# A change to a kernel

A Trainium2 kernel in raw Bass. Each change is traced through the code before it is run; then its result is given, and at the end why.

## The inputs

From the reference program:

~~~python
kernel_name = 'mk_conv_attn_hybrid_d2_conv_nchw512_r4_2d766f'
~~~

The reference program's inputs, by name, type and shape:

~~~text
x: float32 [8, 128, 16, 16]
L0_conv_w_phi: float32 [64, 128]
L0_conv_w_theta: float32 [64, 128]
L0_conv_w_g: float32 [64, 128]
L0_conv_w_mask: float32 [128, 64]
L1_attn_qkv_w: float32 [384, 128]
L1_attn_proj_w: float32 [128, 128]
L1_attn_proj_b: float32 [128]
L1_ffn_kernel: float32 [128, 128]
L1_ffn_bias: float32 [128]
L1_ffn_input_scale: float32 [1]
L1_ffn_kernel_scale: float32 [1]
L1_ffn_output_grad_scale: float32 [1]
~~~

## The kernel

This version passes the check below.

~~~python
from contextlib import ExitStack
import concourse.bass as bass
from concourse import mybir
F32 = mybir.dt.float32
BF16 = mybir.dt.bfloat16
FP8 = mybir.dt.float8e4
ALU = mybir.AluOpType
ACT = mybir.ActivationFunctionType
AX = mybir.AxisListType
UNITS = 8
C = 128
HALF = 128
TOK = 2 * HALF
INTER = 64
HEADS = 8
PAIRS = HEADS // 2
D = C // HEADS
RADIUS = (4, 8)
KINDS = len(RADIUS)
QW = C // HEADS
KW = QW + 2 * RADIUS[1]
WINDOWS = TOK // QW
BANKS = 2
WB = WINDOWS // BANKS
PAD = RADIUS[1]
PADDED = PAD + TOK + PAD
SCALE = float(D) ** -0.5
NEG = -1.0e37
LN_EPS = 1e-5
E4M3_MAX = 448.0
TINY = 2.0 ** -5
ACT_HEADS = 3
def hybrid_block_kernel(nc, x, w_phi, w_theta, w_g, w_mask, qkv_w, proj_w, proj_b,
                        ffn_kernel, ffn_bias, input_scale, kernel_scale, out):
    ctx = ExitStack()
    with ctx:
        def sb(name, shape, dt=F32):
            return ctx.enter_context(nc.sbuf_tensor(name, shape, dt))
        def sem(name):
            return ctx.enter_context(nc.semaphore(name))
        phi_w = sb("phi_w", [INTER, C])
        theta_w = sb("theta_w", [INTER, C])
        g_w = sb("g_w", [INTER, C])
        mask_w = sb("mask_w", [C, INTER])
        mask_wt = sb("mask_wt", [INTER, C])
        qkv_rows = sb("qkv_rows", [C, 3, C])
        proj_rows = sb("proj_rows", [C, C])
        bilinear_t = sb("bilinear_t", [C, C])
        gmask_t = sb("gmask_t", [C, C])
        qkv_t = sb("qkv_t", [C, 3, C])
        proj_t = sb("proj_t", [C, C])
        proj_bias = sb("proj_bias", [HALF, C])
        ffn_k = sb("ffn_k", [C, C])
        ffn_kc = sb("ffn_kc", [C, C])
        ffn_ks = sb("ffn_ks", [C, C])
        k_half8 = sb("k_half8", [C, C], FP8)
        k_tiny8 = sb("k_tiny8", [C, C], FP8)
        k_tinyhalf8 = sb("k_tinyhalf8", [C, C], FP8)
        k_part = sb("k_part", [C, 2, C])
        kq = sb("kq", [C, C], BF16)
        kq_twice = sb("kq_twice", [C, C], BF16)
        kq_minus = sb("kq_minus", [C, C], BF16)
        bias_raw = sb("bias_raw", [C, 1])
        bias_bf = sb("bias_bf", [C, 1], BF16)
        bias_col = sb("bias_col", [C, 1])
        scales = sb("scales", [C, 2])
        scale_inv = sb("scale_inv", [C, 2])
        scale_prod = sb("scale_prod", [C, 1])
        identity = sb("identity", [C, C])
        head_mask = sb("head_mask", [C, HEADS])
        pair_mask = sb("pair_mask", [C, PAIRS])
        parity_mask = sb("parity_mask", [C, 2])
        query_sel = sb("query_sel", [QW, HEADS, QW], BF16)
        band_mask = sb("band_mask", [QW, WINDOWS, KINDS, KW], BF16)
        minus_half = sb("minus_half", [HALF, 2])
        ln_eps = sb("ln_eps", [HALF, 2])
        x_all = sb("x_all", [C, UNITS, TOK])
        t_all = sb("t_all", [HALF, UNITS, TOK])
        tb_all = sb("tb_all", [HALF, UNITS, TOK])
        out_all = sb("out_all", [C, UNITS, TOK])
        x_cur = sb("x_cur", [C, TOK])
        u_sb = sb("u_sb", [C, TOK])
        col_nmax = sb("col_nmax", [HALF, 1])
        col_sum = sb("col_sum", [HALF, 1])
        col_inv = sb("col_inv", [HALF, 1])
        e_sb = sb("e_sb", [HALF, HALF])
        g_sb = sb("g_sb", [HALF, TOK])
        st1 = sb("st1", [HALF, 2, 6])
        mv1 = sb("mv1", [HALF, 2, 2])
        ve1 = sb("ve1", [HALF, 2])
        rstd1 = sb("rstd1", [HALF, 2])
        z_sb = sb("z_sb", [HALF, TOK])
        zt_sb = sb("zt_sb", [C, TOK])
        qt_sb = sb("qt_sb", [C, TOK])
        q_bd = sb("q_bd", [C, WINDOWS, HEADS, QW])
        k_pad = sb("k_pad", [C, PADDED])
        v_pad = sb("v_pad", [C, PADDED])
        v_win = sb("v_win", [C, WINDOWS, 32])
        v_bd = sb("v_bd", [C, WINDOWS, C])
        row_max = sb("row_max", [C, BANKS, WB, KINDS])
        row_sum = sb("row_sum", [C, BANKS, WB, KINDS])
        row_inv = sb("row_inv", [C, BANKS, WB, KINDS])
        diff = sb("diff", [C, BANKS, WB, KINDS, KW])
        expd = sb("expd", [C, BANKS, WB, KINDS, KW])
        prob2 = sb("prob2", [C, BANKS, WB, KINDS, KW])
        prob = sb("prob", [C, BANKS, WB, KW])
        prob_t = sb("prob_t", [C, BANKS, WB, 32])
        att_even = sb("att_even", [C, WINDOWS, QW])
        att_t = sb("att_t", [C, WINDOWS, QW])
        t2_sb = sb("t2_sb", [HALF, TOK])
        st2 = sb("st2", [HALF, 2, 6])
        mv2 = sb("mv2", [HALF, 2, 2])
        ve2 = sb("ve2", [HALF, 2])
        rstd2 = sb("rstd2", [HALF, 2])
        z2_sb = sb("z2_sb", [HALF, TOK])
        t2b = sb("t2b", [C, TOK])
        y_sb = sb("y_sb", [C, TOK])
        y_tiny = sb("y_tiny", [C, TOK])
        y_half8 = sb("y_half8", [C, TOK], FP8)
        y_tiny8 = sb("y_tiny8", [C, TOK], FP8)
        y_tinyhalf8 = sb("y_tinyhalf8", [C, TOK], FP8)
        bank = [ctx.enter_context(nc.psum_tensor(f"bank{i}", [128, 512], F32)) for i in range(8)]
        ps_u, ps_attn, ps_zt = bank[0][:, 0:TOK], bank[0][:, 0:HALF], bank[0][:, 0:TOK]
        ps_g, ps_t = bank[1][:, 0:TOK], bank[1][:, 0:TOK]
        ps_q, ps_k = bank[2][:, 0:TOK], bank[2][:, TOK:2 * TOK]
        ps_v = bank[3][:, 0:TOK]
        ps_scores = [bank[4 + g][:, :] for g in range(BANKS)]
        ps_pv, ps_z2t, ps_t2t = bank[6][:, :], bank[6][:, 0:TOK], bank[6][:, TOK:2 * TOK]
        ps_proj, ps_ffn = bank[7][:, 0:TOK], bank[7][:, 0:TOK]
        x_first, x_rest = sem("x_first"), sem("x_rest")
        bilinear_in, gmask_in, qkv_in, proj_in = sem("bilinear_in"), sem("gmask_in"), sem("qkv_in"), sem("proj_in")
        ffn_in = sem("ffn_in")
        pool_const = sem("pool_const")
        identity_made, masks_made, heads_made, zeros_made = (
            sem("identity_made"), sem("masks_made"), sem("heads_made"), sem("zeros_made"))
        weight_mm, weight_done = sem("weight_mm"), sem("weight_done")
        quant_step, parity_made, kernel_done = sem("quant_step"), sem("parity_made"), sem("kernel_done")
        x_ready = sem("x_ready")
        u_mm, u_done = sem("u_mm"), sem("u_done")
        attn_mm, g_mm = sem("attn_mm"), sem("g_mm")
        nmax_done, e_done, inv_done, g_done = sem("nmax_done"), sem("e_done"), sem("inv_done"), sem("g_done")
        t_mm, t_kept = sem("t_mm"), sem("t_kept")
        stats1, aggr1, var1, rstd1_done = sem("stats1"), sem("aggr1"), sem("var1"), sem("rstd1_done")
        z_done, zt_mm, zt_done = sem("z_done"), sem("zt_mm"), sem("zt_done")
        qkv_mm, k_done, v_done, q_done = sem("qkv_mm"), sem("k_done"), sem("v_done"), sem("q_done")
        qbd_act, qbd_dve, vwin_done, vbd_done = sem("qbd_act"), sem("qbd_dve"), sem("vwin_done"), sem("vbd_done")
        tb_done = sem("tb_done")
        scores_mm = [sem(f"scores_mm{g}") for g in range(BANKS)]
        max_done = [sem(f"max_done{g}") for g in range(BANKS)]
        diff_done = [sem(f"diff_done{g}") for g in range(BANKS)]
        exp_done = [sem(f"exp_done{g}") for g in range(BANKS)]
        sum_done = [sem(f"sum_done{g}") for g in range(BANKS)]
        rinv_done = [sem(f"rinv_done{g}") for g in range(BANKS)]
        scaled = [sem(f"scaled{g}") for g in range(BANKS)]
        prob_done = [sem(f"prob_done{g}") for g in range(BANKS)]
        probt_done = [sem(f"probt_done{g}") for g in range(BANKS)]
        pv_mm, even_done, att_done = sem("pv_mm"), sem("even_done"), sem("att_done")
        proj_mm, t2_done = sem("proj_mm"), sem("t2_done")
        stats2, aggr2, var2, rstd2_done = sem("stats2"), sem("aggr2"), sem("var2"), sem("rstd2_done")
        z2_done, z2t_mm, t2b_done = sem("z2_done"), sem("z2t_mm"), sem("t2b_done")
        y_done, yhalf_done, ytiny_done = sem("y_done"), sem("yhalf_done"), sem("ytiny_done")
        tiny8_done, ffn_mm, out_done, out_sent = sem("tiny8_done"), sem("ffn_mm"), sem("out_done"), sem("out_sent")
        def wait(engine, s, units):
            if not (isinstance(units, int) and units <= 0):
                engine.wait_ge(s, units)
        def part(engine):
            engine.wait_ge(zeros_made, 1)
        def pipeline(engine, step):
            for k in range(3):
                step(k, True, k >= 1, k >= 2)
            with engine.Fori(3, UNITS - 1) as k:
                step(k, True, True, True)
            step(UNITS - 1, True, True, True)
            step(UNITS, False, True, True)
            step(UNITS + 1, False, False, True)
        block = ctx.enter_context(nc.Block())
        @block.sync
        def _(sp):
            sp.dma_start(x_cur[:, :], x[0]).then_inc(x_first, 16)
            sp.dma_start(g_w[:, :], w_g).then_inc(gmask_in, 16)
            sp.dma_start(mask_w[:, :], w_mask).then_inc(gmask_in, 16)
            sp.dma_start(qkv_rows[:, :, :], qkv_w.rearrange("(t o) c -> o t c", t=3)).then_inc(qkv_in, 16)
            sp.dma_start(x_all[:, 1:UNITS, :], x[1:UNITS].rearrange("u c t -> c u t")).then_inc(x_rest, 16)
            with sp.Fori(0, UNITS) as u:
                sp.wait_ge(out_done, u + 1)
                sp.dma_start(out[u], out_all[:, u, :]).then_inc(out_sent, 16)
            sp.wait_ge(out_sent, 16 * UNITS)
        @block.tensor
        def _(pe):
            mm = nc.tensor.matmul
            pe.wait_ge(bilinear_in, 32)
            mm(bank[0][:, 0:C], theta_w[:, :], phi_w[:, :], start=True, stop=True).then_inc(weight_mm, 1)
            pe.wait_ge(identity_made, 1)
            pe.wait_ge(gmask_in, 32)
            nc.tensor.transpose(bank[1][0:INTER, 0:C], mask_w[:, :], identity[:, :]).then_inc(weight_mm, 1)
            pe.wait_ge(qkv_in, 16)
            for i in range(3):
                nc.tensor.transpose(bank[3][:, i * C:(i + 1) * C], qkv_rows[:, i, :], identity[:, :]).then_inc(weight_mm, 1)
            pe.wait_ge(proj_in, 32)
            nc.tensor.transpose(bank[3][:, 3 * C:4 * C], proj_rows[:, :], identity[:, :]).then_inc(weight_mm, 1)
            pe.wait_ge(weight_done, 2)
            mm(bank[2][:, 0:C], g_w[:, :], mask_wt[:, :], start=True, stop=True).then_inc(weight_mm, 1)
            pe.wait_ge(weight_done, 5)
            pe.wait_ge(masks_made, 1)
            pe.wait_ge(zeros_made, 1)
            def halves(s):
                return slice(s * HALF, (s + 1) * HALF)
            def apply_bilinear(u):
                wait(pe, x_ready, u)
                if isinstance(u, int) and u == 0:
                    pe.wait_ge(x_first, 16)
                mm(ps_u, bilinear_t[:, :], x_cur[:, :], start=True, stop=True).then_inc(u_mm, 1)
            def attention_and_g(u):
                wait(pe, u_done, u + 1)
                for s in range(2):
                    last = mm(ps_attn, x_cur[:, halves(s)], u_sb[:, halves(s)], start=(s == 0), stop=(s == 1))
                last.then_inc(attn_mm, 1)
                for s in range(2):
                    last = mm(ps_g[:, halves(s)], x_cur[:, halves(s)], gmask_t[:, :], start=True, stop=True)
                last.then_inc(g_mm, 1)
            def mix_tokens(u):
                wait(pe, e_done, u + 1)
                wait(pe, g_done, u + 1)
                mm(ps_t, e_sb[:, :], g_sb[:, :], start=True, stop=False)
                for s in range(2):
                    last = mm(ps_t[:, halves(s)], x_cur[:, halves(s)], identity[:, :], start=False, stop=(s == 1))
                last.then_inc(t_mm, 1)
            def turn_z(u):
                wait(pe, z_done, u + 1)
                for s in range(2):
                    last = nc.tensor.transpose(ps_zt[:, halves(s)], z_sb[:, halves(s)], identity[:, :])
                last.then_inc(zt_mm, 1)
            def project_qkv(u):
                wait(pe, zt_done, u + 1)
                wait(pe, v_done, u)
                for i, o in ((1, ps_k), (2, ps_v), (0, ps_q)):
                    last = mm(o, qkv_t[:, i, :], zt_sb[:, :], start=True, stop=True)
                last.then_inc(qkv_mm, 1)
            def scores(u, g):
                if g == 0:
                    wait(pe, qbd_act, u + 1)
                    wait(pe, qbd_dve, u + 1)
                    wait(pe, k_done, u + 1)
                wait(pe, diff_done[g], u)
                mm(ps_scores[g], query_sel[:, :, :].rearrange("p h q -> p (h q)"),
                   band_mask[:, g * WB:(g + 1) * WB, :, :].rearrange("p w k n -> p (w k n)"),
                   start=True, stop=False)
                for w in range(g * WB, (g + 1) * WB):
                    o = ps_scores[g].rearrange("p (w n) -> p w n", w=WB)[:, w - g * WB, :]
                    keys = k_pad[:, w * QW:w * QW + KW].unsqueeze(1).to_broadcast([C, KINDS, KW])
                    last = mm(o, q_bd[:, w, :, :].rearrange("p h q -> p (h q)"), keys,
                              start=False, stop=(w == (g + 1) * WB - 1))
                last.then_inc(scores_mm[g], 1)
            def weigh_values(u):
                wait(pe, vbd_done, u + 1)
                for g in range(BANKS):
                    wait(pe, probt_done[g], u + 1)
                    for w in range(WB):
                        at = g * WB + w
                        last = mm(ps_pv[:, at * 32:(at + 1) * 32], v_bd[:, at, :], prob_t[:, g, w, :],
                                  start=True, stop=True)
                last.then_inc(pv_mm, 1)
            def project(u):
                wait(pe, att_done, u + 1)
                a = att_t[:, :, :].rearrange("p w q -> p (w q)")
                for s in range(2):
                    last = mm(ps_proj[:, halves(s)], a[:, halves(s)], proj_t[:, :], start=True, stop=True)
                last.then_inc(proj_mm, 1)
            def turn_back(u):
                wait(pe, z2_done, u + 1)
                for s in range(2):
                    nc.tensor.transpose(ps_z2t[:, halves(s)], z2_sb[:, halves(s)], identity[:, :])
                for s in range(2):
                    last = nc.tensor.transpose(ps_t2t[:, halves(s)], t2_sb[:, halves(s)], identity[:, :])
                last.then_inc(z2t_mm, 1)
            def feed_forward(u):
                part(pe)
                if isinstance(u, int) and u == 0:
                    pe.wait_ge(kernel_done, 3)
                wait(pe, yhalf_done, u + 1)
                wait(pe, tiny8_done, u + 1)
                mm(ps_ffn, kq_twice[:, :], y_half8[:, :], start=True, stop=False)
                mm(ps_ffn, kq[:, :], y_tiny8[:, :], start=False, stop=False)
                mm(ps_ffn, kq_minus[:, :], y_tinyhalf8[:, :], start=False, stop=True).then_inc(ffn_mm, 1)
            def step(k, a, b, c):
                if a:
                    apply_bilinear(k)
                if b:
                    scores(k - 1, 0)
                if a:
                    attention_and_g(k)
                if b:
                    scores(k - 1, 1)
                if c:
                    weigh_values(k - 2)
                if a:
                    mix_tokens(k)
                if c:
                    project(k - 2)
                if a:
                    turn_z(k)
                if c:
                    turn_back(k - 2)
                if a:
                    project_qkv(k)
                if c:
                    feed_forward(k - 2)
            pipeline(pe, step)
        @block.scalar
        def _(act):
            act.dma_start(theta_w[:, :], w_theta).then_inc(bilinear_in, 16)
            act.dma_start(phi_w[:, :], w_phi).then_inc(bilinear_in, 16)
            act.dma_start(proj_rows[:, :], proj_w).then_inc(proj_in, 16)
            act.dma_start(proj_bias[:, :], proj_b.unsqueeze(0).to_broadcast([HALF, C])).then_inc(proj_in, 16)
            act.dma_start(ffn_k[:, :], ffn_kernel).then_inc(ffn_in, 16)
            act.dma_start(bias_raw[:, :], ffn_bias.unsqueeze(1)).then_inc(ffn_in, 16)
            act.dma_start(scales[:, 0:1], input_scale.unsqueeze(0).to_broadcast([C, 1])).then_inc(ffn_in, 16)
            act.dma_start(scales[:, 1:2], kernel_scale.unsqueeze(0).to_broadcast([C, 1])).then_inc(ffn_in, 16)
            nc.scalar.preload_act_table(ACT.Exp)
            act.wait_ge(weight_mm, 1)
            nc.scalar.copy(bilinear_t[:, :], bank[0][:, 0:C]).then_inc(weight_done, 1)
            act.wait_ge(weight_mm, 2)
            nc.scalar.copy(mask_wt[:, :], bank[1][0:INTER, 0:C]).then_inc(weight_done, 1)
            act.wait_ge(weight_mm, 6)
            nc.scalar.copy(qkv_t[:, :, :].rearrange("p t c -> p (t c)"), bank[3][:, 0:3 * C]).then_inc(weight_done, 1)
            nc.scalar.copy(proj_t[:, :], bank[3][:, 3 * C:4 * C]).then_inc(weight_done, 1)
            act.wait_ge(weight_mm, 7)
            nc.scalar.copy(gmask_t[:, :], bank[2][:, 0:C]).then_inc(weight_done, 1)
            act.wait_ge(heads_made, 1)
            act.wait_ge(parity_made, 1)
            def copy_u(u):
                wait(act, u_mm, u + 1)
                wait(act, attn_mm, u)
                nc.scalar.copy(u_sb[:, :], ps_u).then_inc(u_done, 1)
            def column_exp(u):
                wait(act, nmax_done, u + 1)
                wait(act, t_mm, u)
                nc.scalar.activation(e_sb[:, :], ps_attn, ACT.Exp, bias=col_nmax[:, 0:1], scale=1.0,
                                     accum_out=col_sum[:, 0:1]).then_inc(e_done, 1)
            def scale_g(u):
                wait(act, g_mm, u + 1)
                wait(act, inv_done, u + 1)
                nc.scalar.activation(g_sb[:, :], ps_g, ACT.Copy, scale=col_inv[:, 0:1]).then_inc(g_done, 1)
            def keep_t(u):
                wait(act, t_mm, u + 1)
                nc.scalar.copy(t_all[:, u, :], ps_t).then_inc(t_kept, 1)
            def copy_zt(u):
                wait(act, zt_mm, u + 1)
                nc.scalar.copy(zt_sb[:, :], ps_zt).then_inc(zt_done, 1)
            def copy_qkv(u):
                wait(act, qkv_mm, u + 1)
                wait(act, scores_mm[1], u)
                nc.scalar.copy(k_pad[:, PAD:PAD + TOK], ps_k).then_inc(k_done, 1)
                wait(act, qbd_dve, u)
                nc.scalar.copy(qt_sb[:, :], ps_q).then_inc(q_done, 1)
                for h in range(ACT_HEADS):
                    last = nc.scalar.activation(q_bd[:, :, h, :], ps_q.rearrange("p (w q) -> p w q", q=QW),
                                                ACT.Copy, scale=head_mask[:, h:h + 1])
                last.then_inc(qbd_act, 1)
                wait(act, vwin_done, u)
                nc.scalar.mul(v_pad[:, PAD:PAD + TOK], ps_v, 1.0 / KINDS).then_inc(v_done, 1)
            def band_exp(u, g):
                wait(act, diff_done[g], u + 1)
                wait(act, scaled[g], u)
                wait(act, sum_done[g], u)
                nc.scalar.activation(expd[:, g].rearrange("p w k n -> p (w k n)"),
                                     diff[:, g].rearrange("p w k n -> p (w k n)"),
                                     ACT.Exp, scale=SCALE).then_inc(exp_done[g], 1)
            def pick_even(u):
                wait(act, pv_mm, u + 1)
                wait(act, att_done, u)
                nc.scalar.activation(att_even[:, :, :],
                                     ps_pv.rearrange("p (w e q) -> p w e q", e=2, q=QW)[:, :, 0, :],
                                     ACT.Copy, scale=parity_mask[:, 0:1]).then_inc(even_done, 1)
            def add_bias(u):
                if isinstance(u, int) and u == 0:
                    act.wait_ge(quant_step, 2)
                wait(act, z2t_mm, u + 1)
                wait(act, y_done, u + 1)
                wait(act, out_done, u)
                nc.scalar.activation(t2b[:, :], ps_t2t, ACT.Identity, bias=bias_col[:, 0:1],
                                     scale=1.0).then_inc(t2b_done, 1)
            def tiny_to_fp8(u):
                part(act)
                wait(act, ytiny_done, u + 1)
                wait(act, ffn_mm, u)
                nc.scalar.activation(y_tiny8[:, :], y_tiny[:, :], ACT.Copy, saturate=False)
                nc.scalar.activation(y_tinyhalf8[:, :], y_tiny[:, :], ACT.Copy, scale=0.5,
                                     saturate=False).then_inc(tiny8_done, 1)
            def step(k, a, b, c):
                if a:
                    copy_u(k)
                if b:
                    band_exp(k - 1, 0)
                if a:
                    column_exp(k)
                    scale_g(k)
                if b:
                    band_exp(k - 1, 1)
                if c:
                    pick_even(k - 2)
                if a:
                    keep_t(k)
                    copy_zt(k)
                if c:
                    add_bias(k - 2)
                    tiny_to_fp8(k - 2)
                if a:
                    copy_qkv(k)
            pipeline(act, step)
        @block.vector
        def _(dve):
            v = nc.vector
            dve.wait_ge(heads_made, 1)
            v.tensor_reduce(parity_mask[:, :], head_mask[:, :].rearrange("p (i e) -> p e i", e=2),
                            AX.X, ALU.add).then_inc(parity_made, 1)
            def quantise_kernel():
                dve.wait_ge(ffn_in, 64)
                v.tensor_copy(bias_bf[:, :], bias_raw[:, :]).then_inc(quant_step, 1)
                dve.wait_ge(quant_step, 1)
                v.tensor_copy(bias_col[:, :], bias_bf[:, :]).then_inc(quant_step, 1)
                v.reciprocal(scale_inv[:, :], scales[:, :]).then_inc(quant_step, 1)
                v.tensor_tensor(scale_prod[:, :], scales[:, 0:1], scales[:, 1:2], ALU.mult).then_inc(quant_step, 1)
                dve.wait_ge(quant_step, 4)
                v.tensor_scalar(ffn_ks[:, :], ffn_k[:, :], scale_inv[:, 1:2], E4M3_MAX, ALU.mult, ALU.min).then_inc(quant_step, 1)
                dve.wait_ge(quant_step, 5)
                v.tensor_scalar(k_half8[:, :], ffn_ks[:, :], -E4M3_MAX, 0.5, ALU.max, ALU.mult, saturate=False).then_inc(quant_step, 1)
                v.tensor_scalar(ffn_kc[:, :], ffn_ks[:, :], TINY, -TINY, ALU.min, ALU.max).then_inc(quant_step, 1)
                dve.wait_ge(quant_step, 7)
                v.tensor_scalar(k_tiny8[:, :], ffn_kc[:, :], 1.0, None, ALU.mult, saturate=False).then_inc(quant_step, 1)
                v.tensor_scalar(k_tinyhalf8[:, :], ffn_kc[:, :], 0.5, None, ALU.mult, saturate=False).then_inc(quant_step, 1)
                dve.wait_ge(quant_step, 9)
                v.scalar_tensor_tensor(k_part[:, 0, :], k_tinyhalf8[:, :], -2.0, k_tiny8[:, :],
                                       ALU.mult, ALU.add).then_inc(quant_step, 1)
                dve.wait_ge(quant_step, 10)
                v.scalar_tensor_tensor(k_part[:, 1, :], k_half8[:, :], 2.0, k_part[:, 0, :],
                                       ALU.mult, ALU.add).then_inc(quant_step, 1)
                dve.wait_ge(quant_step, 11)
                v.tensor_copy(kq[:, :], k_part[:, 1, :]).then_inc(kernel_done, 1)
                v.tensor_scalar(kq_twice[:, :], k_part[:, 1, :], 2.0, None, ALU.mult).then_inc(kernel_done, 1)
                v.tensor_scalar(kq_minus[:, :], k_part[:, 1, :], -2.0, None, ALU.mult).then_inc(kernel_done, 1)
            def halves(s):
                return slice(s * HALF, (s + 1) * HALF)
            def column_max(u):
                wait(dve, attn_mm, u + 1)
                v.tensor_reduce(col_nmax[:, :], ps_attn, AX.X, ALU.max, negate=True).then_inc(nmax_done, 1)
            def column_inverse(u):
                wait(dve, e_done, u + 1)
                wait(dve, g_done, u)
                v.reciprocal(col_inv[:, :], col_sum[:, :]).then_inc(inv_done, 1)
            def stats_first(u):
                wait(dve, t_kept, u + 1)
                v.bn_stats(st1[:, 0, :], t_all[:, u, halves(0)])
                v.bn_stats(st1[:, 1, :], t_all[:, u, halves(1)]).then_inc(stats1, 1)
                part(dve)
                wait(dve, stats1, u + 1)
                v.bn_aggr(mv1[:, 0, :], st1[:, 0, :])
                v.bn_aggr(mv1[:, 1, :], st1[:, 1, :]).then_inc(aggr1, 1)
            def norm_first(u):
                wait(dve, rstd1_done, u + 1)
                wait(dve, zt_mm, u)
                for s in range(2):
                    last = v.tensor_scalar(z_sb[:, halves(s)], t_all[:, u, halves(s)], mv1[:, s, 0:1],
                                           rstd1[:, s:s + 1], ALU.subtract, ALU.mult)
                last.then_inc(z_done, 1)
            def spread_heads(u):
                wait(dve, q_done, u + 1)
                wait(dve, scores_mm[1], u)
                for h in range(ACT_HEADS, HEADS):
                    last = v.tensor_scalar(q_bd[:, :, h, :], qt_sb[:, :].rearrange("p (w q) -> p w q", q=QW),
                                           head_mask[:, h:h + 1], None, ALU.mult)
                last.then_inc(qbd_dve, 1)
            def window_values(u):
                wait(dve, v_done, u + 1)
                wait(dve, vbd_done, u)
                windows = bass.AP(v_pad, 0, [[PADDED, C], [QW, WINDOWS], [1, KW]])
                v.transpose(v_win[:, :, :], windows).then_inc(vwin_done, 1)
            def subtract_max(u, g):
                wait(dve, scores_mm[g], u + 1)
                s = ps_scores[g].rearrange("p (w k n) -> p w k n", w=WB, k=KINDS)
                v.tensor_reduce(row_max[:, g], s, AX.X, ALU.max).then_inc(max_done[g], 1)
                wait(dve, max_done[g], u + 1)
                wait(dve, exp_done[g], u)
                v.tensor_tensor(diff[:, g], s, row_max[:, g].unsqueeze(3).to_broadcast([C, WB, KINDS, KW]),
                                ALU.subtract).then_inc(diff_done[g], 1)
            def row_sums(u, g):
                wait(dve, exp_done[g], u + 1)
                v.tensor_reduce(row_sum[:, g], expd[:, g], AX.X, ALU.add).then_inc(sum_done[g], 1)
                wait(dve, sum_done[g], u + 1)
                wait(dve, scaled[g], u)
                v.reciprocal(row_inv[:, g], row_sum[:, g]).then_inc(rinv_done[g], 1)
            def turn_probs(u, g):
                wait(dve, prob_done[g], u + 1)
                wait(dve, pv_mm, u)
                v.transpose(prob_t[:, g].rearrange("p w n -> p (w n)"),
                            prob[:, g].rearrange("p w n -> p (w n)")).then_inc(probt_done[g], 1)
            def pick_odd(u):
                wait(dve, even_done, u + 1)
                wait(dve, proj_mm, u)
                v.scalar_tensor_tensor(att_t[:, :, :], ps_pv.rearrange("p (w e q) -> p w e q", e=2, q=QW)[:, :, 1, :],
                                       parity_mask[:, 1:2], att_even[:, :, :], ALU.mult, ALU.add).then_inc(att_done, 1)
            def residual(u):
                wait(dve, proj_mm, u + 1)
                wait(dve, tb_done, u + 1)
                wait(dve, z2t_mm, u)
                v.tensor_tensor(t2_sb[:, :], ps_proj, tb_all[:, u, :], ALU.add).then_inc(t2_done, 1)
            def stats_second(u):
                wait(dve, t2_done, u + 1)
                v.bn_stats(st2[:, 0, :], t2_sb[:, halves(0)])
                v.bn_stats(st2[:, 1, :], t2_sb[:, halves(1)]).then_inc(stats2, 1)
                part(dve)
                wait(dve, stats2, u + 1)
                v.bn_aggr(mv2[:, 0, :], st2[:, 0, :])
                v.bn_aggr(mv2[:, 1, :], st2[:, 1, :]).then_inc(aggr2, 1)
            def norm_second(u):
                wait(dve, rstd2_done, u + 1)
                for s in range(2):
                    last = v.tensor_scalar(z2_sb[:, halves(s)], t2_sb[:, halves(s)], mv2[:, s, 0:1],
                                           rstd2[:, s:s + 1], ALU.subtract, ALU.mult)
                last.then_inc(z2_done, 1)
            def quantise(u):
                wait(dve, z2t_mm, u + 1)
                wait(dve, tiny8_done, u)
                wait(dve, ffn_mm, u)
                v.tensor_scalar(y_sb[:, :], ps_z2t, scale_inv[:, 0:1], E4M3_MAX, ALU.mult, ALU.min).then_inc(y_done, 1)
                wait(dve, y_done, u + 1)
                v.tensor_scalar(y_tiny[:, :], y_sb[:, :], TINY, -TINY, ALU.min, ALU.max).then_inc(ytiny_done, 1)
                v.tensor_scalar(y_half8[:, :], y_sb[:, :], -E4M3_MAX, 0.5, ALU.max, ALU.mult,
                                saturate=False).then_inc(yhalf_done, 1)
            def result(u):
                wait(dve, ffn_mm, u + 1)
                wait(dve, t2b_done, u + 1)
                v.scalar_tensor_tensor(out_all[:, u, :], ps_ffn, scale_prod[:, 0:1], t2b[:, :],
                                       ALU.mult, ALU.add).then_inc(out_done, 1)
            def step(k, a, b, c):
                if b:
                    subtract_max(k - 1, 0)
                if a:
                    column_max(k)
                    column_inverse(k)
                if b:
                    subtract_max(k - 1, 1)
                    row_sums(k - 1, 0)
                if c:
                    pick_odd(k - 2)
                if a:
                    stats_first(k)
                if b:
                    row_sums(k - 1, 1)
                if c:
                    residual(k - 2)
                    stats_second(k - 2)
                if a:
                    norm_first(k)
                if b:
                    turn_probs(k - 1, 0)
                if c:
                    norm_second(k - 2)
                    quantise(k - 2)
                if a:
                    spread_heads(k)
                    window_values(k)
                if b:
                    turn_probs(k - 1, 1)
                if c:
                    result(k - 2)
                if isinstance(k, int) and k == 0:
                    quantise_kernel()
            pipeline(dve, step)
        @block.gpsimd
        def _(pool):
            p = nc.gpsimd
            p.memset(identity[:, :], 0.0).then_inc(pool_const, 1)
            pool.wait_ge(pool_const, 1)
            p.affine_select(out=identity[:, :], in_=identity[:, :], compare_op=ALU.not_equal, fill=1.0, base=0,
                            pattern=[[-1, C]], channel_multiplier=1).then_inc(identity_made, 1)
            p.memset(head_mask[:, :], 1.0).then_inc(pool_const, 1)
            pool.wait_ge(pool_const, 2)
            p.affine_select(out=head_mask[:, :], in_=head_mask[:, :], compare_op=ALU.is_ge, fill=0.0, base=0,
                            pattern=[[-D, HEADS]], channel_multiplier=1).then_inc(pool_const, 1)
            pool.wait_ge(pool_const, 3)
            p.affine_select(out=head_mask[:, :], in_=head_mask[:, :], compare_op=ALU.is_ge, fill=0.0, base=D - 1,
                            pattern=[[D, HEADS]], channel_multiplier=-1).then_inc(heads_made, 1)
            p.memset(query_sel[:, :, :], 0.0).then_inc(pool_const, 1)
            pool.wait_ge(pool_const, 4)
            p.affine_select(out=query_sel[:, :, :], in_=query_sel[:, :, :], compare_op=ALU.not_equal, fill=1.0, base=0,
                            pattern=[[0, HEADS], [-1, QW]], channel_multiplier=1).then_inc(pool_const, 1)
            p.memset(band_mask[:, :, :, :], 0.0).then_inc(pool_const, 1)
            pool.wait_ge(pool_const, 6)
            steps = 6
            for kind, r in enumerate(RADIUS):
                for sign in (1, -1):
                    m = band_mask[:, :, kind, :]
                    p.affine_select(out=m, in_=m, compare_op=ALU.is_ge, fill=NEG, base=r - sign * PAD,
                                    pattern=[[0, WINDOWS], [sign, KW]], channel_multiplier=-sign).then_inc(pool_const, 1)
                    steps += 1
                    pool.wait_ge(pool_const, steps)
            m = band_mask[:, 0, :, 0:PAD]
            p.memset(m, NEG)
            m = band_mask[:, WINDOWS - 1, :, KW - PAD:KW]
            p.memset(m, NEG).then_inc(masks_made, 1)
            p.memset(k_pad[:, 0:PAD], 0.0)
            p.memset(k_pad[:, PAD + TOK:PADDED], 0.0)
            p.memset(v_pad[:, 0:PAD], 0.0)
            p.memset(v_pad[:, PAD + TOK:PADDED], 0.0).then_inc(zeros_made, 1)
            p.memset(minus_half[:, :], -0.5)
            p.memset(ln_eps[:, :], LN_EPS)
            p.memset(pair_mask[:, :], 1.0).then_inc(pool_const, 1)
            for sign, base in ((1, 0), (-1, C // PAIRS - 1)):
                steps += 1
                pool.wait_ge(pool_const, steps)
                p.affine_select(out=pair_mask[:, :], in_=pair_mask[:, :], compare_op=ALU.is_ge, fill=0.0, base=base,
                                pattern=[[-sign * (C // PAIRS), PAIRS]], channel_multiplier=sign).then_inc(pool_const, 1)
            pool.wait_ge(pool_const, steps + 1)
            def fetch_x(u):
                part(pool)
                wait(pool, t_mm, u)
                p.tensor_copy(x_cur[:, :], x_all[:, u, :]).then_inc(x_ready, 1)
            def rstd_first(u):
                wait(pool, aggr1, u + 1)
                p.tensor_tensor(ve1[:, :], mv1[:, :, 1], ln_eps[:, :], ALU.add).then_inc(var1, 1)
                wait(pool, var1, u + 1)
                p.tensor_tensor(rstd1[:, :], ve1[:, :], minus_half[:, :], ALU.pow).then_inc(rstd1_done, 1)
            def rstd_second(u):
                wait(pool, aggr2, u + 1)
                p.tensor_tensor(ve2[:, :], mv2[:, :, 1], ln_eps[:, :], ALU.add).then_inc(var2, 1)
                wait(pool, var2, u + 1)
                p.tensor_tensor(rstd2[:, :], ve2[:, :], minus_half[:, :], ALU.pow).then_inc(rstd2_done, 1)
            def add_proj_bias(u):
                wait(pool, t_kept, u + 1)
                b = proj_bias[:, :].unsqueeze(1).to_broadcast([HALF, 2, C])
                p.tensor_tensor(tb_all[:, u, :].rearrange("p (s c) -> p s c", s=2),
                                t_all[:, u, :].rearrange("p (s c) -> p s c", s=2), b, ALU.add).then_inc(tb_done, 1)
            def spread_values(u):
                part(pool)
                wait(pool, vwin_done, u + 1)
                wait(pool, pv_mm, u)
                for i in range(PAIRS):
                    last = p.tensor_scalar(v_bd[:, :, 32 * i:32 * (i + 1)], v_win[:, :, :], pair_mask[:, i:i + 1],
                                           None, ALU.mult)
                last.then_inc(vbd_done, 1)
            def scale_probs(u, g):
                wait(pool, rinv_done[g], u + 1)
                p.tensor_tensor(prob2[:, g], expd[:, g],
                                row_inv[:, g].unsqueeze(3).to_broadcast([C, WB, KINDS, KW]), ALU.mult).then_inc(scaled[g], 1)
                wait(pool, scaled[g], u + 1)
                wait(pool, probt_done[g], u)
                p.tensor_tensor(prob[:, g], prob2[:, g, :, 0, :], prob2[:, g, :, 1, :], ALU.add).then_inc(prob_done[g], 1)
            def step(k, a, b, c):
                if b:
                    add_proj_bias(k - 1)
                    scale_probs(k - 1, 0)
                if a:
                    rstd_first(k)
                    if not isinstance(k, int) or k + 1 < UNITS:
                        if isinstance(k, int) and k == 0:
                            pool.wait_ge(x_rest, 16)
                        fetch_x(k + 1)
                if b:
                    scale_probs(k - 1, 1)
                if c:
                    rstd_second(k - 2)
                if b:
                    spread_values(k - 1)
            pool.wait_ge(proj_in, 32)
            pipeline(pool, step)
_INS = ['x', 'L0_conv_w_phi', 'L0_conv_w_theta', 'L0_conv_w_g', 'L0_conv_w_mask', 'L1_attn_qkv_w',
        'L1_attn_proj_w', 'L1_attn_proj_b', 'L1_ffn_kernel', 'L1_ffn_bias', 'L1_ffn_input_scale',
        'L1_ffn_kernel_scale']
def kernel(**inputs):
    import numpy as _np
    import concourse.bacc as _bacc
    from concourse import mybir as _mybir
    from concourse.bass_utils import run_bass_kernel_spmd as _run
    nc = _bacc.Bacc("TRN2", target_bir_lowering=False, num_devices=1)
    arrays, args = {}, []
    for name in _INS:
        a = _np.ascontiguousarray(inputs[name])
        shape = a.shape
        if name == 'x':
            a = a.reshape(UNITS, C, TOK)
        arrays[f"in_{name}_dram"] = a
        args.append(nc.dram_tensor(f"in_{name}_dram", a.shape, _mybir.dt.from_np(a.dtype), kind="ExternalInput").ap())
    args.append(nc.dram_tensor("out_0_dram", (UNITS, C, TOK), _mybir.dt.float32, kind="ExternalOutput").ap())
    hybrid_block_kernel(nc, *args)
    r = _run(nc, [arrays], core_ids=[0])
    return _np.asarray(r.results[0]["out_0_dram"]).reshape(UNITS, C, 16, 16)
~~~

## The check

Each version is built for the chip and then run in the instruction-level simulator with its race detector on. The run must end, and the outputs must be finite and agree with the reference within bounds. A version can fail by a data race, a semaphore race, a deadlock, NaN or inf, wrong values, a read of memory that it has not written, or a refusal by the build. The simulator fills memory that was never written with NaN and refuses most reads of bytes that still belong to an earlier tile.

## Change 1, to the kernel above

~~~diff
--- before.py
+++ after.py
@@ -74,7 +74,6 @@
         band_mask = sb("band_mask", [QW, WINDOWS, KINDS, KW], BF16)
         minus_half = sb("minus_half", [HALF, 2])
         ln_eps = sb("ln_eps", [HALF, 2])
-        x_all = sb("x_all", [C, UNITS, TOK])
         t_all = sb("t_all", [HALF, UNITS, TOK])
         tb_all = sb("tb_all", [HALF, UNITS, TOK])
         out_all = sb("out_all", [C, UNITS, TOK])
@@ -127,7 +126,6 @@
         ps_scores = [bank[4 + g][:, :] for g in range(BANKS)]
         ps_pv, ps_z2t, ps_t2t = bank[6][:, :], bank[6][:, 0:TOK], bank[6][:, TOK:2 * TOK]
         ps_proj, ps_ffn = bank[7][:, 0:TOK], bank[7][:, 0:TOK]
-        x_first, x_rest = sem("x_first"), sem("x_rest")
         bilinear_in, gmask_in, qkv_in, proj_in = sem("bilinear_in"), sem("gmask_in"), sem("qkv_in"), sem("proj_in")
         ffn_in = sem("ffn_in")
         pool_const = sem("pool_const")
@@ -135,7 +133,7 @@
             sem("identity_made"), sem("masks_made"), sem("heads_made"), sem("zeros_made"))
         weight_mm, weight_done = sem("weight_mm"), sem("weight_done")
         quant_step, parity_made, kernel_done = sem("quant_step"), sem("parity_made"), sem("kernel_done")
-        x_ready = sem("x_ready")
+        x_in = sem("x_in")
         u_mm, u_done = sem("u_mm"), sem("u_done")
         attn_mm, g_mm = sem("attn_mm"), sem("g_mm")
         nmax_done, e_done, inv_done, g_done = sem("nmax_done"), sem("e_done"), sem("inv_done"), sem("g_done")
@@ -168,22 +166,30 @@
         def pipeline(engine, step):
             for k in range(3):
                 step(k, True, k >= 1, k >= 2)
-            with engine.Fori(3, UNITS - 1) as k:
+            with engine.Fori(3, UNITS) as k:
                 step(k, True, True, True)
-            step(UNITS - 1, True, True, True)
             step(UNITS, False, True, True)
             step(UNITS + 1, False, False, True)
         block = ctx.enter_context(nc.Block())
         @block.sync
         def _(sp):
-            sp.dma_start(x_cur[:, :], x[0]).then_inc(x_first, 16)
+            sp.dma_start(x_cur[:, :], x[0]).then_inc(x_in, 16)
             sp.dma_start(g_w[:, :], w_g).then_inc(gmask_in, 16)
             sp.dma_start(mask_w[:, :], w_mask).then_inc(gmask_in, 16)
             sp.dma_start(qkv_rows[:, :, :], qkv_w.rearrange("(t o) c -> o t c", t=3)).then_inc(qkv_in, 16)
-            sp.dma_start(x_all[:, 1:UNITS, :], x[1:UNITS].rearrange("u c t -> c u t")).then_inc(x_rest, 16)
-            with sp.Fori(0, UNITS) as u:
+            def load(u):
+                sp.wait_ge(t_mm, u)
+                sp.dma_start(x_cur[:, :], x[u]).then_inc(x_in, 16)
+            def store(u):
                 sp.wait_ge(out_done, u + 1)
                 sp.dma_start(out[u], out_all[:, u, :]).then_inc(out_sent, 16)
+            load(1)
+            load(2)
+            with sp.Fori(3, UNITS) as u:
+                load(u)
+                store(u - 3)
+            for u in range(UNITS - 3, UNITS):
+                store(u)
             sp.wait_ge(out_sent, 16 * UNITS)
         @block.tensor
         def _(pe):
@@ -206,9 +212,7 @@
             def halves(s):
                 return slice(s * HALF, (s + 1) * HALF)
             def apply_bilinear(u):
-                wait(pe, x_ready, u)
-                if isinstance(u, int) and u == 0:
-                    pe.wait_ge(x_first, 16)
+                pe.wait_ge(x_in, 16 * (u + 1))
                 mm(ps_u, bilinear_t[:, :], x_cur[:, :], start=True, stop=True).then_inc(u_mm, 1)
             def attention_and_g(u):
                 wait(pe, u_done, u + 1)
@@ -372,6 +376,13 @@
                 nc.scalar.activation(att_even[:, :, :],
                                      ps_pv.rearrange("p (w e q) -> p w e q", e=2, q=QW)[:, :, 0, :],
                                      ACT.Copy, scale=parity_mask[:, 0:1]).then_inc(even_done, 1)
+            def spread_values(u):
+                wait(act, vwin_done, u + 1)
+                wait(act, pv_mm, u)
+                for i in range(PAIRS):
+                    last = nc.scalar.activation(v_bd[:, :, 32 * i:32 * (i + 1)], v_win[:, :, :], ACT.Copy,
+                                                scale=pair_mask[:, i:i + 1])
+                last.then_inc(vbd_done, 1)
             def add_bias(u):
                 if isinstance(u, int) and u == 0:
                     act.wait_ge(quant_step, 2)
@@ -401,6 +412,9 @@
                     pick_even(k - 2)
                 if a:
                     keep_t(k)
+                if b:
+                    spread_values(k - 1)
+                if a:
                     copy_zt(k)
                 if c:
                     add_bias(k - 2)
@@ -574,20 +588,24 @@
             pool.wait_ge(pool_const, 1)
             p.affine_select(out=identity[:, :], in_=identity[:, :], compare_op=ALU.not_equal, fill=1.0, base=0,
                             pattern=[[-1, C]], channel_multiplier=1).then_inc(identity_made, 1)
-            p.memset(head_mask[:, :], 1.0).then_inc(pool_const, 1)
-            pool.wait_ge(pool_const, 2)
-            p.affine_select(out=head_mask[:, :], in_=head_mask[:, :], compare_op=ALU.is_ge, fill=0.0, base=0,
-                            pattern=[[-D, HEADS]], channel_multiplier=1).then_inc(pool_const, 1)
-            pool.wait_ge(pool_const, 3)
-            p.affine_select(out=head_mask[:, :], in_=head_mask[:, :], compare_op=ALU.is_ge, fill=0.0, base=D - 1,
-                            pattern=[[D, HEADS]], channel_multiplier=-1).then_inc(heads_made, 1)
-            p.memset(query_sel[:, :, :], 0.0).then_inc(pool_const, 1)
-            pool.wait_ge(pool_const, 4)
+            p.memset(head_mask[:, :], 1.0)
+            p.memset(pair_mask[:, :], 1.0).then_inc(pool_const, 1)
+            steps = 2
+            for sign in (1, -1):
+                for m, wide, n in ((head_mask, D, HEADS), (pair_mask, 2 * D, PAIRS)):
+                    pool.wait_ge(pool_const, steps)
+                    p.affine_select(out=m[:, :], in_=m[:, :], compare_op=ALU.is_ge, fill=0.0,
+                                    base=0 if sign == 1 else wide - 1, pattern=[[-sign * wide, n]],
+                                    channel_multiplier=sign).then_inc(pool_const, 1)
+                    steps += 1
+            pool.wait_ge(pool_const, steps)
+            p.memset(query_sel[:, :, :], 0.0).then_inc(heads_made, 1)
+            pool.wait_ge(heads_made, 1)
             p.affine_select(out=query_sel[:, :, :], in_=query_sel[:, :, :], compare_op=ALU.not_equal, fill=1.0, base=0,
                             pattern=[[0, HEADS], [-1, QW]], channel_multiplier=1).then_inc(pool_const, 1)
             p.memset(band_mask[:, :, :, :], 0.0).then_inc(pool_const, 1)
-            pool.wait_ge(pool_const, 6)
-            steps = 6
+            steps += 2
+            pool.wait_ge(pool_const, steps)
             for kind, r in enumerate(RADIUS):
                 for sign in (1, -1):
                     m = band_mask[:, :, kind, :]
@@ -604,18 +622,8 @@
             p.memset(v_pad[:, 0:PAD], 0.0)
             p.memset(v_pad[:, PAD + TOK:PADDED], 0.0).then_inc(zeros_made, 1)
             p.memset(minus_half[:, :], -0.5)
-            p.memset(ln_eps[:, :], LN_EPS)
-            p.memset(pair_mask[:, :], 1.0).then_inc(pool_const, 1)
-            for sign, base in ((1, 0), (-1, C // PAIRS - 1)):
-                steps += 1
-                pool.wait_ge(pool_const, steps)
-                p.affine_select(out=pair_mask[:, :], in_=pair_mask[:, :], compare_op=ALU.is_ge, fill=0.0, base=base,
-                                pattern=[[-sign * (C // PAIRS), PAIRS]], channel_multiplier=sign).then_inc(pool_const, 1)
+            p.memset(ln_eps[:, :], LN_EPS).then_inc(pool_const, 1)
             pool.wait_ge(pool_const, steps + 1)
-            def fetch_x(u):
-                part(pool)
-                wait(pool, t_mm, u)
-                p.tensor_copy(x_cur[:, :], x_all[:, u, :]).then_inc(x_ready, 1)
             def rstd_first(u):
                 wait(pool, aggr1, u + 1)
                 p.tensor_tensor(ve1[:, :], mv1[:, :, 1], ln_eps[:, :], ALU.add).then_inc(var1, 1)
@@ -631,14 +639,6 @@
                 b = proj_bias[:, :].unsqueeze(1).to_broadcast([HALF, 2, C])
                 p.tensor_tensor(tb_all[:, u, :].rearrange("p (s c) -> p s c", s=2),
                                 t_all[:, u, :].rearrange("p (s c) -> p s c", s=2), b, ALU.add).then_inc(tb_done, 1)
-            def spread_values(u):
-                part(pool)
-                wait(pool, vwin_done, u + 1)
-                wait(pool, pv_mm, u)
-                for i in range(PAIRS):
-                    last = p.tensor_scalar(v_bd[:, :, 32 * i:32 * (i + 1)], v_win[:, :, :], pair_mask[:, i:i + 1],
-                                           None, ALU.mult)
-                last.then_inc(vbd_done, 1)
             def scale_probs(u, g):
                 wait(pool, rinv_done[g], u + 1)
                 p.tensor_tensor(prob2[:, g], expd[:, g],
@@ -652,16 +652,10 @@
                     scale_probs(k - 1, 0)
                 if a:
                     rstd_first(k)
-                    if not isinstance(k, int) or k + 1 < UNITS:
-                        if isinstance(k, int) and k == 0:
-                            pool.wait_ge(x_rest, 16)
-                        fetch_x(k + 1)
                 if b:
                     scale_probs(k - 1, 1)
                 if c:
                     rstd_second(k - 2)
-                if b:
-                    spread_values(k - 1)
             pool.wait_ge(proj_in, 32)
             pipeline(pool, step)
 _INS = ['x', 'L0_conv_w_phi', 'L0_conv_w_theta', 'L0_conv_w_g', 'L0_conv_w_mask', 'L1_attn_qkv_w',
~~~

### Trace

1. Hunks in order.
 - SBUF: `x_all` removed.
 - Semaphores: `x_first`, `x_rest`, `x_ready` replaced by `x_in`.
 - `pipeline`: the loop becomes `Fori(3, UNITS)` and the peeled step 7 goes.
 - sync: `load(u)` fills `x_cur` directly behind `t_mm`; loads and stores interleave.
 - tensor: `apply_bilinear` waits `x_in` at `16 * (u + 1)`.
 - scalar: gains `spread_values` (reads `v_win`, `pair_mask`; writes `v_bd`), placed after `keep_t`.
 - gpsimd setup: `head_mask` and `pair_mask` are built in one loop, `heads_made` moves to the `query_sel` memset, and `pool_const` is recounted.
 - gpsimd loop: `fetch_x` and `spread_values` removed.

2. Pipeline trips. Steps 0, 1, 2 are unrolled, k=3..7 run in the loop, and 8 and 9 are peeled. The old peel of step 7 was needed for `k + 1 < UNITS` in `fetch_x`, which is gone. First-unit waits such as `isinstance(u, int) and u == 0` in `add_bias` and `feed_forward` fall in step 2, still unrolled. Every unit 0..7 gets each stage once.

3. Can a load overwrite `x_cur` while it is read? Its readers are `apply_bilinear`, `attention_and_g` and `mix_tokens`, all on TensorE. `load(u)` does `sp.wait_ge(t_mm, u)`, and `t_mm` reaches u when the last matmul of `mix_tokens(u-1)` completes. The Trainium skill's TensorE page states that matmuls start and end in program order, so all earlier reads of unit u-1 are finished. No other engine names `x_cur`, so that overlap is excluded.

4. Can two DMAs on `x_in` mix their increments? The skill's DMA page warns that two transfers in flight on one semaphore can satisfy a wait with partial counts. DMA 0 raises it to 16. DMA 1 is issued only after `t_mm >= 1`, and the matmul behind that count follows PE's wait for `x_in >= 16`. Unit 3: issue needs `t_mm >= 3`, which follows the wait for 48; PE then waits 64. Last: 128. At most one of these DMAs is in flight at a time, so each wait has a single meaning. The write-after-write between loads is ordered by the same chain.

5. Does the sync queue hang, with stores between loads? It issues load 1, load 2, then load 3, store 0, load 4, store 1, up to load 7, store 4, then stores 5, 6, 7. `store(u-3)` needs `out_done >= u-2`, from `result(u-3)` in DVE step u-1. That needs `feed_forward(u-3)` in PE step u-1, and the inputs to those come from steps u-1 and earlier. `load(u+1)` stands behind that store and is needed only by PE step u+1. `load(u)` itself needs `mix_tokens(u-1)` in step u-1. No arrow runs back. Indices u-3 run 0..4, then 5..7, so all eight units are stored and `out_sent` reaches 128.

6. Did the old `x_ready` wait order anything else for PE? It carried `t_mm` and some Pool progress.
 - Bank 0: `apply_bilinear(u)` overwrites `ps_zt` of u-1, but `project_qkv(u-1)` earlier waited `zt_done >= u`.
 - Bank 1: `attention_and_g(u)` overwrites `ps_t`, but waits `u_done >= u+1`, and `copy_u(u)` follows `keep_t(u-1)` on ScalarE's strict FIFO.
 - Masks and pads: PE waits `masks_made` and `zeros_made` in setup.
 Nothing leaned on the removed wait.

7. Pool setup counts. The identity memset gives `pool_const` 1. The `head_mask` memset has no increment; the `pair_mask` memset makes 2. The loop runs head waiting 2 to 3, pair waiting 3 to 4, head waiting 4 to 5, pair waiting 5 to 6. Then wait 6, `query_sel` memset raises `heads_made`, and that is awaited. `query_sel` affine makes 7, band memset 8, and `steps` = 6+2 = 8 is awaited. Four band selects make 12, `ln_eps` 13, and `steps + 1` = 13 is awaited. Counts agree.

8. Is the unmarked `head_mask` memset finished at `pool_const >= 2`? The skill's GPSIMD material says each core is FIFO, and completion needs all eight cores with writes drained. A core completes its pair share only after its head share, and both memsets and the select work on the same partitions per core, so the bytes have landed.

9. Mask values. `pair_mask`, first pass: p - 32i >= 0; second: 31 - p + 32i >= 0, the former base `C // PAIRS - 1` = 31. `head_mask`: wide 16, base 15, as before. Both are finished before `heads_made` rises, since Pool waits for 6 first. ScalarE waits `heads_made` before its pipeline, which covers its new read of `pair_mask`; DVE's read of `head_mask` is covered too.

10. `spread_values` on ScalarE. Each activation maps `v_win` [128,16,32] to a [128,16,32] slice of `v_bd`, with a [128,1] scale; SBUF operands and pointer scale are within what the ScalarE page allows. Four slices cover all 128 columns. RAW on `v_win`: `vwin_done >= u+1`. WAR on `v_win`: `window_values` waits `vbd_done >= u`, posted by the last activation on a FIFO engine. WAR on `v_bd`: `pv_mm >= u`. PE reads after `vbd_done >= u+1`. The zero pads of `v_pad` reach DVE through `part(dve)` in `stats_first`, ahead of `window_values`, so dropping `part(pool)` loses nothing.

11. Does its place deadlock ScalarE? In step k, `spread_values(k-1)` waits `vwin_done >= k`, from DVE step k-1, and `pv_mm >= k-1`, from `weigh_values(k-2)` in PE step k, which stands before `mix_tokens(k)`. `keep_t(k)` just ahead already needs `mix_tokens(k)`. `weigh_values(k-2)` needs `vbd_done >= k-1`, from ScalarE step k-1. At k=1 the `pv_mm` wait is skipped. At k=8 the wait is 7, from `weigh_values(6)` in step 8; step 9's `weigh_values(7)` finds 8. `window_values(k)` in DVE step k waits for a spread that stands before `copy_zt(k)`. No cycle.

12. Did Pool lose order for its own buffers? `rstd_first(u)` rewrites `rstd1` behind `aggr1 >= u+1`, after `norm_first(u-1)` on DVE. Reuse of `prob` is guarded by `probt_done`. For `prob2`, `rinv_done` follows an earlier DVE `turn_probs`, which awaited `prob_done`. These chains stand without `fetch_x`.

13. Weighing: no fault was found. The riskiest new access is the DMA into `x_cur` under a shared counter, closed by `sp.wait_ge(t_mm, u)`; next is the read of `pair_mask`, closed by `act.wait_ge(heads_made, 1)`. The forecast is that the version passes.

Verdict before the run: it passes the check (chance of passing: 91 in 100).

### Result

The version passed the check.

## Why change 1 passed

A near version failed with a data race:

~~~text
RaceCondition: Single-core race (core 0)
READ(ln_eps) without proper synchronization with prior op WRITE(ln_eps) which is Pool instruction #28, but this READ is only synchronized with Pool instructions through #26.
Prior Instruction I-1063 :  PL Memset out=[dt.float32@ln_eps_set:[[2, 128], [1, 2]]] mode=Const constant=925353388 
Current Instruction I-1066 :  PL TensorTensor wait:S[aggr1]>=1 out=[dt.float32@ve1_set:[[2, 128], [1, 2]]] in=[dt.float32@mv1_set+1:[[4, 128], [2, 2]], dt.float32@ln_eps_set:[[2, 128], [1, 2]]] op=AluOpType.add  update:S[var1]++1
~~~

From that version to this one:

~~~diff
--- before.py
+++ after.py
@@ -623,5 +623,6 @@
             p.memset(v_pad[:, PAD + TOK:PADDED], 0.0).then_inc(zeros_made, 1)
             p.memset(minus_half[:, :], -0.5)
-            p.memset(ln_eps[:, :], LN_EPS)
+            p.memset(ln_eps[:, :], LN_EPS).then_inc(pool_const, 1)
+            pool.wait_ge(pool_const, steps + 1)
             def rstd_first(u):
                 wait(pool, aggr1, u + 1)
~~~

The place most easily broken is the tail of the Pool setup. The change drops the `pair_mask` block that followed the `ln_eps` memset, and with it the increments that came after that memset and the waits of the block's loop. In the earlier kernel, the `pair_mask` memset and its selects posted `pool_const` behind it, and `pool.wait_ge(pool_const, steps + 1)` ended the setup.

The change restores the order with `p.memset(ln_eps[:, :], LN_EPS).then_inc(pool_const, 1)` and the same wait. The count is 2 after the `pair_mask` memset, 6 after four selects, 8 after `query_sel` and `band_mask`, 12 after four band selects and 13 with `ln_eps`. `steps + 1` is 13.

The near version lacks exactly this increment and wait. Its message names the pair: the Memset of `ln_eps`, Pool instruction #28, and the TensorTensor of `rstd_first`, ordered only through #26. That read waits only on `aggr1`. Likely #26 is the last `v_pad` memset, whose `zeros_made` reaches Pool through `part(dve)` and `aggr1`. The unmarked `minus_half` and `ln_eps` memsets follow it.

The rule comes from the message: program order on Pool does not order a write before a later read; a completed wait or an explicit drain must. `x_cur` is closed by `sp.wait_ge(t_mm, u)`. What the near version does on a chip was not run.

The trace in hindsight. Step 7 decided it: it reached "`ln_eps` 13, and `steps + 1` = 13 is awaited", and the recount gives 13. It did so only as a count; no step asks what orders the read of `ln_eps` in `rstd_first`, and step 13 names the `x_cur` load and the `pair_mask` read as the riskiest and does not mention it. The pass settles, for the simulator, the shared `x_in` counter of step 4, the unmarked `head_mask` memset of step 8 and the possible cycles of steps 5 and 11. No step rested on a left-out line.

To carry over. When a change removes a setup block on Pool, check whether its increments and waits also covered earlier unmarked memsets, and trace each such buffer to its first Pool read for a completed wait.
